# Two shifted-window transformer layers over 32 images of 192 channels

A Trainium2 kernel in raw Bass, and a series of changes to it. Each change is traced through the code, then its result is given.

Each engine runs its own program. On PE, ACT, Vector and Pool, slots -8 to 3 fill a software pipeline, an image loop of 32 trips runs slots 4 to 19, and slots 20 to 27 drain it. Sync loads `x_img` and stores `y_img`. Pool reorders pixels into windows and normalises, PE transposes and multiplies fp16 high and low parts, ACT evacuates PSUM and evaluates exp and Gelu, and Vector computes statistics, low parts and residuals. The order comes from counting semaphores: `when` waits for `it * COUNT[name] + (n + 1 + AHEAD[name] + CREDIT)`, so a step and an image name one exact count. PE shares `ps_tr` among several transposes, and `take_tr` makes each of them wait for the reader that the call before recorded in `tr_reader`.

## The inputs

The reference program's inputs, by name, type and shape:

~~~text
x: float32 [32, 192, 32, 32]
L0_conv_qkv_w: float32 [192, 576]
L0_conv_qkv_b: float32 [576]
L0_conv_proj_w: float32 [192, 192]
L0_conv_proj_b: float32 [192]
L0_conv_rel_bias: float32 [225, 12]
L0_conv_norm1_g: float32 [192]
L0_conv_norm1_b: float32 [192]
L0_conv_norm2_g: float32 [192]
L0_conv_norm2_b: float32 [192]
L0_conv_fc1_w: float32 [192, 768]
L0_conv_fc1_b: float32 [768]
L0_conv_fc2_w: float32 [768, 192]
L0_conv_fc2_b: float32 [192]
L1_conv_gamma1: float32 [192]
L1_conv_beta1: float32 [192]
L1_conv_w_qkv: float32 [192, 576]
L1_conv_b_qkv: float32 [576]
L1_conv_w_proj: float32 [192, 192]
L1_conv_b_proj: float32 [192]
L1_conv_gamma2: float32 [192]
L1_conv_beta2: float32 [192]
L1_conv_w_fc1: float32 [192, 768]
L1_conv_b_fc1: float32 [768]
L1_conv_w_fc2: float32 [768, 192]
L1_conv_b_fc2: float32 [192]
~~~

## The kernel

This version passes the check below. Parts that the changes do not touch are left out, as marked.

~~~python
from contextlib import ExitStack
import concourse.bass as bass
from concourse import mybir
F32 = mybir.dt.float32
F16 = mybir.dt.float16
BF16 = mybir.dt.bfloat16
ALU = mybir.AluOpType
ACT = mybir.ActivationFunctionType
AX = mybir.AxisListType
IMAGES, C, SIDE = 32, 192, 32
HEADS, HD = 12, 16
PAIRS = HEADS // 2
WS, SHIFT = 8, 4
WIN = WS * WS
TOK = 2 * WIN
TILES = SIDE * SIDE // TOK
LAYERS = 2
STEPS = LAYERS * TILES
GROUP = 4
PHASES = STEPS // GROUP
HID = 4 * C
HC = HID // 128
CB = 64
WSCALE = 64.0
UNSCALE = 1.0 / WSCALE
QSCALE = HD ** -0.5
VW = HD + 1
CREDIT = 4
FIRST, LAST = 4, 4 + STEPS
EPS = 1e-5
KINDS = 4
REGIONS = 4
def visit(n):
    layer, group = ((1, 1), (0, 1), (1, 0), (0, 0))[n // GROUP % PHASES]
    return layer, group * GROUP + n % GROUP
def visit_in_layer(n):
    layer, _ = visit(n)
    return (n + (0 if layer else GROUP)) // (2 * GROUP) * GROUP + n % GROUP
def mlp_phase(s):
    return (s - FIRST) // GROUP - 1, (s - FIRST) % GROUP
def window_pieces(t):
    i, jp = t // 2, t % 2
    rows = [(0, WS, WS * i + SHIFT)] if i < 3 else [(0, SHIFT, SIDE - SHIFT), (SHIFT, SHIFT, 0)]
    cols = [(0, 2, 0, WS, SHIFT)] if jp == 0 else [
        (0, 1, 0, WS, 2 * WS + SHIFT), (1, 1, 0, SHIFT, SIDE - SHIFT), (1, 1, SHIFT, SHIFT, 0)]
    return [(w0, nw, r0, nr, c0, nc, row, col) for r0, nr, row in rows for w0, nw, c0, nc, col in cols]
def box_pairs(t, tile_view, image_view):
# ... lines 48 to 50 left out
    for w0, nw, r0, nr, c0, nc, row, col in window_pieces(t):
        if nw == 2:
            for k in range(2):
                out.append((tv[:, k, :, r0:r0 + nr, :],
                            iv[:, k, row:row + nr, col:col + 2 * WS].rearrange("p r (w c) -> p w r c", w=2)))
        else:
            out.append((tv[:, :, w0, r0:r0 + nr, c0:c0 + nc], iv[:, :, row:row + nr, col:col + nc]))
    return out
def swin_program(nc, x, layers, rel_bias, ident_in, q_mask_in, k_mask_in, out):
    H2 = C // 2
    with ExitStack() as ctx:
        def sb(name, shape, dt):
            return ctx.enter_context(nc.sbuf_tensor(name, shape, dt))
        def sem(name):
            return ctx.enter_context(nc.semaphore(name))
        banks = [ctx.enter_context(nc.psum_tensor(f"bank{i}", [128, 512], F32)) for i in range(4)]
        ps_s = ctx.enter_context(nc.psum_tensor("ps_s", [128, 2, 512], F32))
        ps_t = ctx.enter_context(nc.psum_tensor("ps_t", [128, 2, 512], F32))
# ... lines 69 to 94 left out
        b_fc1 = [sb(f"b_fc1{l}", [128, HC], F32) for l in range(LAYERS)]
        x_img = sb("x_img", [H2, 2, SIDE * SIDE], F32)
        x_win = sb("x_win", [H2, 2, SIDE * SIDE], F32)
        y_img = sb("y_img", [H2, 2, SIDE * SIDE], F32)
# ... lines 99 to 124 left out
        hid = sb("hid", [128, 2, GROUP * TOK], F32)
        hid16 = sb("hid16", [128, 2, HC, GROUP * TOK], F16)
        const_in = [sem(f"const_in{i}") for i in range(3)]
        norm_in = [sem(f"norm_in{l}") for l in range(LAYERS)]
        w_in = [sem(f"w_in{j}") for j in range(4 * LAYERS)]
        folded = sem("folded")
        made = sem("made")
        dve_chain = sem("dve_chain")
        tables = sem("tables")
        pool_chain = sem("pool_chain")
        COUNT = {name: STEPS for name in (
            "bn1a bn1b bn1 ln1b ln1 hi1 lo1 tr1 xt_done qk_mm v_mm mask_set qk_hi qk_lo v_hi v_lo tqk q_evac "
            "k_evac s_mm max_done shift exp_done tp p_hi p_lo pv o_evac inv_done o_norm o_hi o_lo to ot_done "
            "pr resid1 bn2a bn2b bn2 ln2b ln2 hi2 lo2 tr2 ht_done fc2 resid2").split()}
        AHEAD = dict.fromkeys(COUNT, GROUP)
        COUNT |= {name: PHASES * HC for name in ("fc1", "gelu", "h_hi", "h_lo")}
        AHEAD |= {name: HC for name in ("fc1", "gelu", "h_hi", "h_lo")}
        COUNT |= {name: TILES for name in ("xtr", "x_in", "otr", "y_ready")}
        AHEAD |= {name: 0 for name in ("xtr", "x_in", "otr", "y_ready")}
        COUNT["exp_loaded"], AHEAD["exp_loaded"] = PHASES, 1
        S = {name: sem(name) for name in COUNT}
        x_loaded = sem("x_loaded")
        x_ordered = sem("x_ordered")
        y_stored = sem("y_stored")
        def when(eng, it, name, n):
            eng.wait_ge(S[name], it * COUNT[name] + (n + 1 + AHEAD[name] + CREDIT))
        def stream(n, which):
            layer, t = visit(n)
            return x_tok[:, t, :] if layer else (x_new, x_mid)[which][:, t % GROUP, :]
        def run(eng, slot):
            for s in range(-2 * GROUP, FIRST):
                slot(0, s, lambda n: n >= -GROUP)
            with eng.Fori(0, IMAGES) as it:
                for s in range(FIRST, LAST):
                    slot(it, s, lambda n: True)
            for s in range(LAST, STEPS + GROUP + 8):
                slot(IMAGES - 1, s, lambda n: n < STEPS + GROUP)
        def v_places(n, par, w, part):
            src = ps_v[w * WIN:(w + 1) * WIN, 0:C].rearrange("p (g a d) -> p g a d", a=2, d=HD)[:, :, par]
            return src, v_blk[par * 64:par * 64 + 64, n % 2, part, :, par, w, 0:HD]
        block = ctx.enter_context(nc.Block())
        A, B = slice(CB, C), slice(0, CB)
        @block.sync
        def _(sp):
            sp.sem_inc(y_stored, 16)
            span = 2 * WS - 1
            def twice(v, a, n):
                return bass.AP(tensor=v.tensor, offset=v.offset + a, ap=[[0, 2], [n, CB], [1, n]])
            def column(v, a):
                return v[a:a + 128].rearrange("(c a) -> c a", a=1)
            for l, L in enumerate(layers):
                for i, name in enumerate(("g1", "b1", "g2", "b2")):
                    sp.dma_start(cols[:, l, i, 0:1], column(L[name], CB)).then_inc(norm_in[l], 16)
                    sp.dma_start(cols[:, l, i, 1:2], twice(L[name], 0, 1)).then_inc(norm_in[l], 16)
                for k, (name, n) in enumerate((("wqkv", 3 * C), ("wproj", C), ("wfc1", HID), ("wfc2", 0))):
                    j = 4 * l + k
                    if j >= 2:
                        sp.wait_ge(made, j)
                    if n:
                        sp.dma_start(stage[:, j % 2, 0, 0:n], L[name][A, :]).then_inc(w_in[j], 16)
                        sp.dma_start(stage[:, j % 2, 1, 0:n], twice(L[name], 0, n)).then_inc(w_in[j], 16)
                    else:
                        sp.dma_start(stage[:, j % 2].rearrange("p a n -> p (a n)")[:, 0:HC * C]
                                     .rearrange("p (m c) -> p m c", m=HC),
                                     L[name].rearrange("(m p) c -> p m c", p=128)).then_inc(w_in[j], 16)
                    if k == 0:
                        for i, (bias, m) in enumerate((("bqkv", 3 * C), ("bproj", C), ("bfc2", C))):
                            o = (0, 3 * C, 4 * C)[i]
                            sp.dma_start(row[:, o:o + m], L[bias].rearrange("(a c) -> a c", a=1)).then_inc(w_in[j], 16)
                        sp.dma_start(vcol[:, 0:1], column(L["bqkv"], 2 * C + CB)).then_inc(w_in[j], 16)
                        sp.dma_start(vcol[:, 1:2], twice(L["bqkv"], 2 * C, 1)).then_inc(w_in[j], 16)
                    if k == 2:
                        sp.dma_start(b_fc1[l][:, :], L["bfc1"].rearrange("(m p) -> p m", p=128),
                                     allow_slow_non_contiguous=True).then_inc(w_in[j], 16)
                    if j == 0:
                        sp.dma_start(ident[:, :], ident_in).then_inc(const_in[0], 16)
                        sp.dma_start(x_img[:, :, :], x[0].rearrange("(k p) h w -> p k (h w)", k=2)).then_inc(x_loaded, 16)
                    if j == 1:
                        for w in range(2):
                            for qr in range(WS):
                                src = bass.AP(tensor=rel_bias.tensor, offset=rel_bias.offset + qr * span * HEADS,
                                              ap=[[HEADS, WS], [span * HEADS, WS], [1, WS * HEADS]])
                                p0 = w * WIN + qr * WS
                                sp.dma_start(rel[p0:p0 + WS, :, :].rearrange("p (a b) h -> p a (b h)", a=WS), src)\
                                    .then_inc(const_in[2], 16)
                        sp.dma_start(q_mask[:, :], q_mask_in).then_inc(const_in[1], 16)
                        sp.dma_start(k_mask[:, :, :], k_mask_in).then_inc(const_in[1], 16)
            def next_image(it):
                sp.wait_ge(x_ordered, 2 * it + 2)
                following = (it + 1) % IMAGES
                sp.dma_start(x_img[:, :, :], x[following if isinstance(it, int) else sp.snap(following)]
                             .rearrange("(k p) h w -> p k (h w)", k=2)).then_inc(x_loaded, 16)
            def store(image):
                sp.dma_start(out[image].rearrange("(k p) h w -> p k (h w)", k=2), y_img[:, :, :])\
                    .then_inc(y_stored, 16)
            next_image(0)
            with sp.Fori(1, IMAGES) as it:
                next_image(it)
                when(sp, it, "y_ready", GROUP - 1)
                store(sp.snap(it - 1))
            when(sp, IMAGES - 1, "y_ready", TILES + GROUP - 1)
            store(IMAGES - 1)
            sp.wait_ge(y_stored, 16 * (IMAGES + 1))
            sp.wait_ge(x_loaded, 16 * (IMAGES + 1))
        W_DMAS = [7, 2, 3, 1]
        @block.tensor
        def _(pe):
            mm = nc.tensor.matmul
            for name in ("tr1", "qk_mm", "v_mm", "tqk", "s_mm", "shift", "tp", "pv", "to", "pr", "tr2", "fc1", "fc2",
                         "xtr", "otr"):
                pe.sem_inc(S[name], CREDIT)
            for l in range(LAYERS):
                sA1, sB1 = cols[:, l, 1, 0:1], cols[0:CB, l, 1, 1:2]
                sA2, sB2 = cols[:, l, 3, 0:1], cols[0:CB, l, 3, 1:2]
                pe.wait_ge(norm_in[l], 16 * 8)
                pe.wait_ge(w_in[4 * l], 16 * W_DMAS[0])
                pe.wait_ge(made, 1 + 4 * l)
                mm(ps_qk[0:1, 0:2 * C], sA1, stage[:, 0, 0, 0:2 * C], start=True, stop=False)
                mm(ps_qk[0:1, 0:2 * C], sB1, stage[0:CB, 0, 1, 0:2 * C], start=False, stop=True)
                for j, cs in enumerate((slice(2 * C + CB, 3 * C), slice(2 * C, 2 * C + CB))):
                    m = cs.stop - cs.start
                    mm(ps_v[0:m, j:j + 1], stage[:, 0, 0, cs], sA1, start=True, stop=False)
                    last = mm(ps_v[0:m, j:j + 1], stage[0:CB, 0, 1, cs], sB1, start=False, stop=True)
                last.then_inc(folded, 1)
                pe.wait_ge(w_in[4 * l + 1], 16 * W_DMAS[1])
                pe.wait_ge(made, 2 + 4 * l)
                mm(ps_o[0:1, 0:C], vcol[:, 0:1], stage[:, 1, 0, 0:C], start=True, stop=False)
                mm(ps_o[0:1, 0:C], vcol[0:CB, 1:2], stage[0:CB, 1, 1, 0:C], start=False, stop=True).then_inc(folded, 1)
                pe.wait_ge(w_in[4 * l + 2], 16 * W_DMAS[2])
                for m in range(HC):
                    cs = slice(m * 128, (m + 1) * 128)
                    mm(ps_s[:, 0, m:m + 1], stage[:, 0, 0, cs], sA2, start=True, stop=False)
                    last = mm(ps_s[:, 0, m:m + 1], stage[0:CB, 0, 1, cs], sB2, start=False, stop=True)
                last.then_inc(folded, 1)
            pe.wait_ge(made, 1 + 4 * LAYERS)
            pe.wait_ge(tables, 1)
            def slot(it, s, live):
                def ge(name, n):
                    when(pe, it, name, n)
                def take_tr(reader, n):
                    ge(*tr_reader)
                    tr_reader[:] = [reader, n]
                def contract(dst, w, lhs_tile, n0, n1, last_block=1, bias=None):
                    if bias is not None:
                        mm(dst, bias_ones[:, :], bias, start=True, stop=False)
                    for i, (blk, part) in enumerate(((0, 0), (2, 0), (0, 1), (1, 2), (last_block, 3))):
                        last = mm(dst, lhs_tile(blk), w[:, part, n0:n1], start=(i == 0 and bias is None), stop=(i == 4))
                    return last
                def transpose3(dst16, src):
                    nc.tensor.transpose(dst16[:, 0:TOK], src[:, 0, A], ident16[:, :])
                    for part in range(2):
                        nc.tensor.transpose(dst16[part * CB:(part + 1) * CB, TOK:2 * TOK], src[:, part, B], ident16[:, :])
                    return nc.tensor.transpose(dst16[:, 2 * TOK:3 * TOK], src[:, 1, A], ident16[:, :])
                def x_transpose(n):
                    layer, t = visit(n)
                    take_tr("x_in", visit_in_layer(n))
                    if t % GROUP == 0:
                        pe.wait_ge(x_ordered, 2 * (it + (n + GROUP) // STEPS) + t // GROUP + 1)
                    for k in range(2):
                        last = nc.tensor.transpose(ps_tr[:, k * H2:(k + 1) * H2], x_win[:, k, t * TOK:(t + 1) * TOK],
                                                   ident[0:H2, 0:H2])
                    last.then_inc(S["xtr"], 1)
                def norm1_transpose(n):
                    take_tr("xt_done", n)
                    if s == FIRST:
                        ge("y_ready", -1)
                    ge("lo1", n)
                    transpose3(ps_tr16, xs[:, 0, n % 2]).then_inc(S["tr1"], 1)
                def qk_product(n):
                    layer, t = visit(n)
                    ge("resid1", n - 4)
                    ge("xt_done", n)
                    contract(ps_qk[:, 0:2 * C], w_qkv[layer], lambda b: xt[:, n % 2, b, :], 0, 2 * C,
                             last_block=3).then_inc(S["qk_mm"], 1)
                def v_product(n):
                    layer, t = visit(n)
                    if in_v is not None:
                        ge("resid2", in_v)
                    else:
                        ge("v_lo", n - 1)
                    contract(ps_v[:, 0:C], w_qkv[layer], lambda b: xt[:, n % 2, b, :], 2 * C, 3 * C)\
                        .then_inc(S["v_mm"], 1)
# ... lines 307 to 317 left out
                def scores(n):
# ... lines 319 to 325 left out
                    if layer == 0:
                        for par in range(2):
                            mm(ps_s[:, par, 0:PAIRS * WIN], pair_ident[:, :], bias_tab[:, par, :, :],
                               start=True, stop=False, skip_group_check=True)
                    else:
                        pe.nop(nofuse=True)
                    for g in range(PAIRS):
                        for w in range(2):
                            for par in range(2):
                                rows = slice(par * 64, par * 64 + 64)
                                tok = slice(w * WIN, (w + 1) * WIN)
                                last = mm(ps_s[w * WIN:(w + 1) * WIN, par, g * WIN:(g + 1) * WIN],
                                          qt[rows, n % 2, g, tok], kt[rows, n % 2, g, tok],
                                          start=(layer == 1 and g == 0), stop=False, skip_group_check=True)
                    last.then_inc(S["s_mm"], 1)
                def shift_scores(n):
                    ge("max_done", n)
                    for par in range(2):
                        last = mm(ps_s[:, par, 0:PAIRS * WIN].rearrange("p (g k) -> p g k", g=PAIRS), neg_ident[:, :],
                                  smax[:, n % 2, par, :].unsqueeze(2).broadcast_to([128, PAIRS, WIN]),
                                  start=False, stop=True, skip_group_check=True)
                    last.then_inc(S["shift"], 1)
                def p_transpose(n):
                    if not live(n + 1):
                        ge("p_lo", n - 1)
                    ge("exp_done", n)
                    for g in range(PAIRS):
                        last = nc.tensor.transpose(ps_t[:, g // 3, (g % 3) * TOK:(g % 3 + 1) * TOK],
                                                   p_tok[:, n % 2, g].rearrange("p a k -> p (a k)"), ident[:, :])
                    last.then_inc(S["tp"], 1)
# ... lines 356 to 365 left out
                def o_transpose(n):
                    q, at = mlp_phase(s - 1)
                    if q >= -1 and at == 1:
                        ge("resid2", q * GROUP + 1)
                    ge("o_lo", n)
                    transpose3(ps_o16, os[:, n % 2]).then_inc(S["to"], 1)
                def projection(n):
                    layer, t = visit(n)
                    if live(n + 3):
                        ge("qk_lo", n + 3)
                    else:
                        ge("resid1", n - 1)
                    ge("ot_done", n)
                    contract(ps_qk[:, 0:C], w_proj[layer], lambda b: ot[:, n % 2, b, :], 0, C, bias=b_out[layer][:, 0, :])\
                        .then_inc(S["pr"], 1)
                def norm2_transpose(n):
                    take_tr("ht_done", n)
                    ge("lo2", n)
                    transpose3(ps_tr16, xs[:, 1, n % 2]).then_inc(S["tr2"], 1)
# ... lines 385 to 396 left out
                def mlp_out(n, bank):
                    layer, t = visit(n)
                    tok = slice((t % GROUP) * TOK, (t % GROUP + 1) * TOK)
                    if n % GROUP == 0:
                        ge("h_lo", p * HC + HC - 1)
                    mm(bank[:, 0:C], bias_ones[:, :], b_out[layer][:, 1, :], start=True, stop=False)
                    for m in range(HC):
                        for i, (hs, ws) in enumerate(((0, 0), (0, 1), (1, 0))):
# ... lines 405 to 407 left out
                def y_transpose(n):
                    layer, t = visit(n)
                    take_tr("y_ready", visit_in_layer(n))
                    ge("resid2", n)
                    for k in range(2):
                        last = nc.tensor.transpose(ps_tr[0:H2, k * TOK:(k + 1) * TOK], x_tok[:, t, k * H2:(k + 1) * H2],
                                                   ident[:, :])
                    last.then_inc(S["otr"], 1)
# ... lines 416 to 418 left out
                hid_slot, out_slot = mlp and place == 0, mlp and place > 0
                in_v = p * GROUP + (0, 0, 2, 3)[place] if out_slot else None
                last_block = out_slot and visit(p * GROUP)[0] == 1
                x_due = live(s + 4) and visit(s + 4)[0] == 0
# ... lines 423 to 470 left out
                if live(s):
                    shift_scores(s)
            tr_reader = ["x_in", -1]
            run(pe, slot)
        @block.scalar
        def _(act):
# ... lines 477 to 480 left out
            act.wait_ge(made, 1 + 4 * LAYERS)
            def slot(it, s, live):
                def ge(name, n):
                    when(act, it, name, n)
                def x_evac(n):
                    ge("xtr", visit_in_layer(n))
                    copy(stream(n, 0), ps_tr[:, 0:C], ACT.Copy).then_inc(S["x_in"], 1)
                def norm2_hi(n):
                    ge("ln2", n)
                    ge("tr2", n - 2)
                    copy(xs[:, 1, n % 2, 0, :], xn[:, 1, n % 2, :], ACT.Copy).then_inc(S["hi2"], 1)
                def xt_evac(n):
                    ge("tr1", n)
                    copy(xt[:, n % 2, 0:3].rearrange("p b t -> p (b t)"), ps_tr16[:, 0:3 * TOK], ACT.Copy)
                    copy(xt[0:CB, n % 2, 3, :], ps_tr16[0:CB, TOK:2 * TOK], ACT.Copy)\
                        .then_inc(S["xt_done"], 1)
                def ht_evac(n):
                    ge("tr2", n)
                    copy(ht[:, n // GROUP % 2, :, (n % GROUP) * TOK:(n % GROUP + 1) * TOK],
                         ps_tr16[:, 0:3 * TOK].rearrange("p (b t) -> p b t", b=3), ACT.Copy).then_inc(S["ht_done"], 1)
                def qk_hi(n):
                    ge("qk_mm", n)
                    for i, places in enumerate((slice(0, 2), slice(0, 3, 2))):
                        src = ps_qk[:, i * C:(i + 1) * C].rearrange("p (h d) -> p h d", d=HD).unsqueeze(2)
                        last = copy(qk[:, n % 2, i * HEADS:(i + 1) * HEADS, places, :],
                                    src.broadcast_to([128, HEADS, 2, HD]), ACT.Copy, scale=UNSCALE)
                    last.then_inc(S["qk_hi"], 1)
                def v_hi(n):
                    ge("v_mm", n)
                    for par in range(2):
                        for w in range(2):
                            src, dst = v_places(n, par, w, 0)
                            last = copy(dst, src, ACT.Copy, scale=UNSCALE)
                    last.then_inc(S["v_hi"], 1)
                def k_evac(n):
                    ge("tqk", n)
                    copy(kt[:, n % 2].rearrange("p g t -> p (g t)"), ps_t16[1][:, 0:PAIRS * TOK], ACT.Copy)\
                        .then_inc(S["k_evac"], 1)
                def exp(n):
                    ge("shift", n)
                    nc.scalar.activation(p_tok[:, n % 2].rearrange("p g a k -> p a g k"),
                                         ps_s[:, :, 0:PAIRS * WIN].rearrange("p a (g k) -> p a g k", g=PAIRS),
                                         ACT.Exp).then_inc(S["exp_done"], 1)
                def p_hi(n):
                    ge("tp", n)
                    copy(pt[:, n % 2, 0].rearrange("p (b g) t -> p b (g t)", b=2), ps_t[:, :, 0:3 * TOK], ACT.Copy)\
                        .then_inc(S["p_hi"], 1)
                def o_evac(n):
                    ge("pv", n)
                    for w in range(2):
                        rows = slice(w * WIN, (w + 1) * WIN)
                        src = ps_o[rows, 0:4 * PAIRS * VW].rearrange("p (h w d) -> p h w d", w=2, d=VW)[:, :, w]
                        last = copy(o_raw[rows, n % 2], src, ACT.Copy)
                    last.then_inc(S["o_evac"], 1)
                def gelu(m):
                    layer, _ = visit(p * GROUP)
                    u = p * HC + m
                    ge("fc1", u)
                    ge("h_lo", u - 2)
                    nc.scalar.activation(hid[:, u % 2, :], ps_s[:, u % 2, :], ACT.Gelu, bias=b_fc1[layer][:, m:m + 1],
                                         scale=UNSCALE).then_inc(S["gelu"], 1)
                def load_exp():
                    ge("exp_loaded", p - 1)
                    nc.scalar.activation(spare[:, :], half[0:1, :], ACT.Exp).then_inc(S["exp_loaded"], 1)
                def y_evac(n):
                    layer, t = visit(n)
                    ge("otr", visit_in_layer(n))
                    if t == 0:
                        act.wait_ge(y_stored, it * 16 + 16)
                    tile = ps_tr[0:H2, 0:2 * TOK].rearrange("p (k t) -> p k t", k=2)
                    for win, img in box_pairs(t, tile, y_img[:, :, :]):
                        last = copy(img, win, ACT.Copy)
                    last.then_inc(S["y_ready"], 1)
# ... lines 554 to 603 left out
        def _(dve):
            v = nc.vector
            for name in ("bn1a", "bn1b", "bn1", "qk_lo", "v_lo", "q_evac", "max_done", "p_lo", "inv_done",
                         "ot_done", "resid1", "bn2a", "bn2b", "bn2", "lo2", "h_lo", "resid2"):
                dve.sem_inc(S[name], CREDIT)
            steps = [0]
            def link(ins):
                steps[0] += 1
                ins.then_inc(dve_chain, 1)
                dve.wait_ge(dve_chain, steps[0])
            v.memset(xt[CB:128, :, 3, :], 1.0)
            link(v.memset(bias_ones[:, :], 0.0))
# ... lines 616 to 623 left out
            for par in range(2):
                for r in range(2):
                    v.memset(v_blk[par * 64:par * 64 + 64, r, 0, :, par, :, HD:VW], 1.0)
            dve.wait_ge(const_in[0], 16)
            for w in range(2):
                v.tensor_tensor(pair_ident[:, w * WIN:(w + 1) * WIN], ident[:, 0:WIN], ident[:, WIN:TOK], ALU.add)
            link(v.tensor_copy(ident16[:, :], ident[:, :]))
            v.tensor_scalar(neg_ident[:, :], ident[:, :], -1.0, None, ALU.mult).then_inc(made, 1)
            def split(hi, lo, src):
                link(v.tensor_copy(hi, src))
                link(v.tensor_tensor(lo, src, hi, ALU.subtract))
            def make_weight(w, place, n, gain, q_cols=0):
                for ab in range(2):
                    for c0, c1, s in ((0, q_cols, WSCALE * QSCALE), (q_cols, n, WSCALE)):
                        if c1 > c0:
                            src, dst = stage[:, place, ab, c0:c1], scaled[:, ab, c0:c1]
                            if gain is None:
                                link(v.tensor_scalar(dst, src, s, None, ALU.mult))
                            else:
                                link(v.tensor_scalar(dst, src, gain[:, ab:ab + 1], s, ALU.mult, ALU.mult))
                    split(w[:, 2 * ab, 0:n], w[:, 2 * ab + 1, 0:n], scaled[:, ab, 0:n])
            for l in range(LAYERS):
                dve.wait_ge(norm_in[l], 16 * 8)
                dve.wait_ge(w_in[4 * l], 16 * W_DMAS[0])
                make_weight(w_qkv[l], 0, 3 * C, cols[:, l, 0, :], q_cols=C)
                dve.wait_ge(folded, 3 * l + 1)
                link(v.tensor_tensor(row[:, 0:2 * C], row[:, 0:2 * C], ps_qk[0:1, 0:2 * C], ALU.add))
                link(v.tensor_scalar(row[:, 0:C], row[:, 0:C], WSCALE * QSCALE, None, ALU.mult))
# ... lines 652 to 657 left out
                v.tensor_tensor(vcol[0:CB, 1:2], vcol[0:CB, 1:2], ps_v[0:CB, 1:2], ALU.add).then_inc(made, 1)
                dve.wait_ge(w_in[4 * l + 1], 16 * W_DMAS[1])
                make_weight(w_proj[l], 1, C, None)
                dve.wait_ge(folded, 3 * l + 2)
                link(v.tensor_tensor(rowsum[:, 0:C], row[:, 3 * C:4 * C], ps_o[0:1, 0:C], ALU.add))
                v.tensor_copy(rowsum[:, C:2 * C], row[:, 4 * C:5 * C]).then_inc(made, 1)
                dve.wait_ge(w_in[4 * l + 2], 16 * W_DMAS[2])
                make_weight(w_fc1[l], 0, HID, cols[:, l, 2, :])
                dve.wait_ge(folded, 3 * l + 3)
                v.tensor_tensor(b_fc1[l][:, :], b_fc1[l][:, :], ps_s[:, 0, 0:HC], ALU.add).then_inc(made, 1)
                dve.wait_ge(w_in[4 * l + 3], 16 * W_DMAS[3])
                flat = stage[:, 1].rearrange("p a n -> p (a n)")[:, 0:HC * C]
                flat2 = scaled[:, :, :].rearrange("p a n -> p (a n)")[:, 0:HC * C]
                link(v.tensor_scalar(flat2, flat, WSCALE, None, ALU.mult))
                split(w_fc2[l][:, 0].rearrange("p m c -> p (m c)"), w_fc2[l][:, 1].rearrange("p m c -> p (m c)"), flat2)
                link(v.tensor_scalar(rowsum[:, :], rowsum[:, :], WSCALE, None, ALU.mult))
                link(v.tensor_copy(row16[:, :], rowsum[:, :]))
                link(v.tensor_copy(b_out[l][0:1, :, :].rearrange("p a c -> p (a c)"), row16[:, :]))
                v.tensor_tensor(b_out[l][32:33, :, :].rearrange("p a c -> p (a c)"), rowsum[:, :], row16[:, :],
                                ALU.subtract).then_inc(made, 1)
            def slot(it, s, live):
                def ge(name, n):
                    when(dve, it, name, n)
                def statistics(n, which):
                    a = "12"[which]
                    layer, _ = visit(n)
                    if which == 1:
                        ge("resid1", n)
                    elif layer == 0:
                        ge("x_in", visit_in_layer(n))
                    elif n >= STEPS - GROUP or s >= FIRST:
                        ge("resid2", n - 3 * GROUP)
                    v.bn_stats(bn6[:, which, n % 2, :], stream(n, which)).then_inc(S[f"bn{a}a"], 1)
                def mean_variance(n, which):
                    a = "12"[which]
                    ge(f"bn{a}a", n)
                    dve.nop(nofuse=True)
                    v.bn_aggr(mv[:, which, n % 2, :], bn6[:, which, n % 2, :]).then_inc(S[f"bn{a}b"], 1)
                def centre(n, which):
                    a, r = "12"[which], n % 2
                    ge(f"bn{a}b", n)
                    ge(("hi1", "ln2")[which], n - 2)
                    dve.nop(nofuse=True)
                    v.tensor_scalar(nmean[:, which, r:r + 1], mv[:, which, r, 0:1], -1.0, None, ALU.mult)
                    v.tensor_scalar(vare[:, which, r:r + 1], mv[:, which, r, 1:2], EPS, None, ALU.add)\
                        .then_inc(S["bn" + a], 1)
                def norm_lo(n):
                    ge("hi2", n)
                    v.tensor_tensor(xs[:, 1, n % 2, 1, :], xn[:, 1, n % 2, :], xs[:, 1, n % 2, 0, :],
                                    ALU.subtract).then_inc(S["lo2"], 1)
                def qk_lo(n):
                    ge("qk_hi", n)
                    for i, place in enumerate((2, 1)):
                        heads = slice(i * HEADS, (i + 1) * HEADS)
                        last = v.scalar_tensor_tensor(
                            out=qk[:, n % 2, heads, place, :],
                            in0=ps_qk[:, i * C:(i + 1) * C].rearrange("p (h d) -> p h d", d=HD), scalar=UNSCALE,
                            in1=qk[:, n % 2, heads, 0, :], op0=ALU.mult, op1=ALU.subtract)
                    last.then_inc(S["qk_lo"], 1)
                def v_lo(n):
                    ge("v_hi", n)
                    for par in range(2):
                        for w in range(2):
                            src, dst = v_places(n, par, w, 1)
                            last = v.scalar_tensor_tensor(out=dst, in0=src, scalar=UNSCALE,
                                                          in1=v_places(n, par, w, 0)[1],
                                                          op0=ALU.mult, op1=ALU.subtract)
                    last.then_inc(S["v_lo"], 1)
                def q_evac(n):
                    ge("tqk", n)
                    v.tensor_copy(qt[:, n % 2].rearrange("p g t -> p (g t)"), ps_t16[0][:, 0:PAIRS * TOK])\
                        .then_inc(S["q_evac"], 1)
                def row_max(n):
                    ge("s_mm", n)
                    v.tensor_reduce(smax[:, n % 2], ps_s[:, :, 0:PAIRS * WIN].rearrange("p a (g k) -> p a g k", g=PAIRS),
                                    AX.X, ALU.max).then_inc(S["max_done"], 1)
                def p_lo(n):
                    ge("p_hi", n)
                    v.tensor_tensor(pt[:, n % 2, 1].rearrange("p (b g) t -> p b (g t)", b=2), ps_t[:, :, 0:3 * TOK],
                                    pt[:, n % 2, 0].rearrange("p (b g) t -> p b (g t)", b=2), ALU.subtract)\
                        .then_inc(S["p_lo"], 1)
                def inverse_sums(n):
                    ge("o_evac", n)
                    v.reciprocal(o_inv[:, n % 2, :], o_raw[:, n % 2, :, HD]).then_inc(S["inv_done"], 1)
                def ot_evac(n):
                    ge("to", n)
                    v.tensor_copy(ot[:, n % 2].rearrange("p b t -> p (b t)"), ps_o16[:, 0:3 * TOK])\
                        .then_inc(S["ot_done"], 1)
                def residual(n, src, out, old, product, done):
                    ge(product, n)
                    v.scalar_tensor_tensor(out=out, in0=src, scalar=UNSCALE, in1=old,
                                           op0=ALU.mult, op1=ALU.add).then_inc(S[done], 1)
                def attention_residual(n):
                    residual(n, ps_qk[:, 0:C], stream(n, 1), stream(n, 0), "pr", "resid1")
                def mlp_residual(n, bank):
                    residual(n, bank[:, 0:C], x_tok[:, visit(n)[1], :], stream(n, 1), "fc2", "resid2")
                def hidden_lo(m):
                    u = p * HC + m
                    ge("gelu", u)
                    ge("h_hi", u)
                    v.tensor_tensor(hid16[:, 1, m, :], hid[:, u % 2, :], hid16[:, 0, m, :], ALU.subtract)\
                        .then_inc(S["h_lo"], 1)
# ... lines 760 to 799 left out
                if mlp and place == 1:
                    mlp_residual(p * GROUP + 1, ps_o)
                norms = [(n, which) for n, which in ((s - 3, 1), (s + 3, 0))
                         if live(n) and not (hid_slot and which == 0)]
                for n, which in norms:
                    statistics(n, which)
                for n, which in norms:
                    mean_variance(n, which)
                for n, which in norms:
                    centre(n, which)
            run(dve, slot)
        @block.gpsimd
        def _(pool):
            g_ = nc.gpsimd
            for name in ("mask_set", "ln1b", "ln1", "hi1", "lo1", "o_norm", "o_hi", "o_lo", "ln2b", "ln2", "h_hi"):
                pool.sem_inc(S[name], CREDIT)
            def order_tile(t):
                for win, img in box_pairs(t, x_win[:, :, t * TOK:(t + 1) * TOK], x_img[:, :, :]):
                    last = g_.tensor_scalar(win, img, 1.0, 0.0, ALU.mult, ALU.add)
                if t % GROUP == GROUP - 1:
                    last.then_inc(x_ordered, 1)
            ORDERED = {4: (0, 1), 5: (2, 3), 12: (4, 5, 6), 13: (7,)}
            def order_tiles(it, s):
                if ORDERED[s][0] % GROUP == 0:
                    when(pool, it, "xtr", ORDERED[s][0] + GROUP - 1)
                if s == FIRST:
                    pool.wait_ge(x_loaded, it * 16 + 32)
                pool.nop(nofuse=True)
                for t in ORDERED[s]:
                    order_tile(t)
# ... lines 830 to 833 left out
            def link(ins):
                steps[0] += 1
                ins.then_inc(pool_chain, 1)
                pool.wait_ge(pool_chain, steps[0])
# ... lines 838 to 852 left out
            pool.wait_ge(made, 1 + 4 * LAYERS)
            def slot(it, s, live):
                def ge(name, n):
                    when(pool, it, name, n)
                def set_mask(n):
                    layer, t = visit(n)
                    kind = 2 * (t // 2 == 3) + t % 2 if layer == 0 else KINDS
                    ge("tqk", n - 2)
                    pool.nop(nofuse=True)
                    g_.tensor_scalar(qk[:, n % 2, HEADS:2 * HEADS, 3, 0:REGIONS],
                                     k_mask[:, kind, :].unsqueeze(1).broadcast_to([128, HEADS, REGIONS]),
                                     1.0, 0.0, ALU.mult, ALU.add).then_inc(S["mask_set"], 1)
                def scale(n, which):
                    a, r = "12"[which], n % 2
                    ge("bn" + a, n)
                    pool.nop(nofuse=True)
                    g_.tensor_tensor(rstd[:, which, r:r + 1], vare[:, which, r:r + 1], half[:, :], ALU.pow)\
                        .then_inc(S[f"ln{a}b"], 1)
                def apply(n, which):
                    a, r = "12"[which], n % 2
                    ge(f"ln{a}b", n)
                    ge("lo" + a, n - 2)
                    pool.nop(nofuse=True)
                    g_.tensor_scalar(xn[:, which, r, :], stream(n, which), nmean[:, which, r:r + 1],
                                     rstd[:, which, r:r + 1], ALU.add, ALU.mult).then_inc(S["ln" + a], 1)
                    if which == 0:
                        ge("tr1", n - 2)
                        pool.nop(nofuse=True)
                        g_.tensor_scalar(xs[:, 0, r, 0, :], stream(n, 0), nmean[:, 0, r:r + 1], rstd[:, 0, r:r + 1],
                                         ALU.add, ALU.mult).then_inc(S["hi1"], 1)
                def o_norm(n):
                    ge("inv_done", n)
                    for dst, done in ((o_tok[:, n % 2, :], "o_norm"), (os[:, n % 2, 0, :], "o_hi")):
                        g_.tensor_tensor(dst.rearrange("p (h d) -> p h d", d=HD), o_raw[:, n % 2, :, 0:HD],
                                         o_inv[:, n % 2, :].unsqueeze(2).broadcast_to([128, HEADS, HD]), ALU.mult)\
                            .then_inc(S[done], 1)
                def o_lo(n):
                    ge("o_hi", n)
                    g_.tensor_tensor(os[:, n % 2, 1, :], o_tok[:, n % 2, :], os[:, n % 2, 0, :], ALU.subtract)\
                        .then_inc(S["o_lo"], 1)
                def norm1_lo(n):
                    ge("hi1", n)
                    g_.tensor_tensor(xs[:, 0, n % 2, 1, :], xn[:, 0, n % 2, :], xs[:, 0, n % 2, 0, :],
                                     ALU.subtract).then_inc(S["lo1"], 1)
                def hidden_hi(m):
                    u = p * HC + m
                    ge("gelu", u)
                    pool.nop(nofuse=True)
                    g_.tensor_scalar(hid16[:, 0, m, :], hid[:, u % 2, :], 1.0, 0.0, ALU.mult, ALU.add)\
                        .then_inc(S["h_hi"], 1)
# ... lines 903 to 929 left out
                if s in ORDERED:
                    order_tiles(it, s)
            run(pool, slot)
_BLOCKS = [
# ... lines 934 to 940 left out
def _constants(np):
# ... lines 942 to 944 left out
    q_mask[np.arange(TOK), np.tile(2 * (r >= SHIFT) + (c >= SHIFT), 2)] = 1.0
# ... lines 946 to 956 left out
def kernel(**inputs):
    import numpy as _np
    import concourse.bacc as _bacc
    from concourse import mybir as _mybir
    from concourse.bass_utils import run_bass_kernel_spmd as _run
    nc = _bacc.Bacc("TRN2", target_bir_lowering=False, num_devices=1)
    ident, q_mask, k_mask = _constants(_np)
    given = {k: inputs[k] for k in inputs} | {"const_ident": ident, "const_q_mask": q_mask, "const_k_mask": k_mask}
    arrays, args = {}, {}
    for name, a in given.items():
        a = _np.ascontiguousarray(a)
        arrays[f"in_{name}_dram"] = a
        args[name] = nc.dram_tensor(f"in_{name}_dram", a.shape, _mybir.dt.from_np(a.dtype), kind="ExternalInput").ap()
    out = nc.dram_tensor("out_0_dram", (IMAGES, C, SIDE, SIDE), _mybir.dt.float32, kind="ExternalOutput").ap()
# ... lines 971 to 976 left out
~~~

## The check

Each version is built for the chip and then run in the instruction-level simulator with its race detector on. The run must end, and the outputs must be finite and agree with the reference within bounds. A version can fail by a data race (a PSUM bank conflict among them), a semaphore race, a deadlock, NaN or inf, wrong values, a read of memory that it has not written, or a refusal by the build. The simulator fills memory that was never written with NaN and refuses most reads of bytes that still belong to an earlier tile.

## Change 1, to the kernel above

~~~diff
--- before.py
+++ after.py
@@ -154,7 +154,7 @@
         def run(eng, slot):
             for s in range(-2 * GROUP, FIRST):
                 slot(0, s, lambda n: n >= -GROUP)
-            with eng.Fori(0, IMAGES) as it:
+            for it in range(0, IMAGES):
                 for s in range(FIRST, LAST):
                     slot(it, s, lambda n: True)
             for s in range(LAST, STEPS + GROUP + 8):
@@ -212,16 +212,16 @@
             def next_image(it):
                 sp.wait_ge(x_ordered, 2 * it + 2)
                 following = (it + 1) % IMAGES
-                sp.dma_start(x_img[:, :, :], x[following if isinstance(it, int) else sp.snap(following)]
+                sp.dma_start(x_img[:, :, :], x[following if isinstance(it, int) else (following)]
                              .rearrange("(k p) h w -> p k (h w)", k=2)).then_inc(x_loaded, 16)
             def store(image):
                 sp.dma_start(out[image].rearrange("(k p) h w -> p k (h w)", k=2), y_img[:, :, :])\
                     .then_inc(y_stored, 16)
             next_image(0)
-            with sp.Fori(1, IMAGES) as it:
+            for it in range(1, IMAGES):
                 next_image(it)
                 when(sp, it, "y_ready", GROUP - 1)
-                store(sp.snap(it - 1))
+                store((it - 1))
             when(sp, IMAGES - 1, "y_ready", TILES + GROUP - 1)
             store(IMAGES - 1)
             sp.wait_ge(y_stored, 16 * (IMAGES + 1))
@@ -262,8 +262,8 @@
                 def ge(name, n):
                     when(pe, it, name, n)
                 def take_tr(reader, n):
-                    ge(*tr_reader)
-                    tr_reader[:] = [reader, n]
+                    when(pe, tr_reader[2] if len(tr_reader) > 2 else it, tr_reader[0], tr_reader[1])
+                    tr_reader[:] = [reader, n, it]
                 def contract(dst, w, lhs_tile, n0, n1, last_block=1, bias=None):
                     if bias is not None:
                         mm(dst, bias_ones[:, :], bias, start=True, stop=False)
~~~

The image loops in `run` and in the sync block become Python `range` loops, the `sp.snap` calls go, and `take_tr` stores `it` with each reader and waits with the stored value. Two things are to be checked: whether the first `take_tr` of each image waits for the count that the preceding reader of `ps_tr` reaches, and whether integer `following` and `it - 1` select the right slices of `x` and `out`.

`run` now writes out slots -8..3 with image 0, slots 4..19 with images 0..31 and slots 20..27 with 31. Python therefore reaches the `take_tr` calls in the order in which PE meets them, and `tr_reader` holds the name, step and image of the call before. An entry `y_ready`, n = 7, stored in image k asks for 8k + 7 + 1 + 0 + 4 = 8k + 12, also when it is used in image k + 1. That is the count which its `y_evac` produces, and `if s == FIRST: ge("y_ready", -1)` gives 8(k + 1) + 4, the same number. The starting entry has two members, so the first call uses its own `it`, 0. Every later `take_tr` wait names the reader of a transpose already issued.

In the sync block `next_image(0)` loads `x[1]`; trips 1..31 load `x[2]`..`x[31]` and then `x[0]`, since 32 % 32 = 0. `store((it - 1))` writes `out[0]`..`out[30]`, and the last `store` writes `out[31]`. With the initial load and `sp.sem_inc(y_stored, 16)`, both closing waits for 16 * 33 = 528 are met.

Verdict: it passes the check.

Result: the version passed the check.

## Change 2, to the kernel above

~~~diff
--- before.py
+++ after.py
@@ -691,12 +691,11 @@
                 def mean_variance(n, which):
                     a = "12"[which]
                     ge(f"bn{a}a", n)
-                    dve.nop(nofuse=True)
                     v.bn_aggr(mv[:, which, n % 2, :], bn6[:, which, n % 2, :]).then_inc(S[f"bn{a}b"], 1)
                 def centre(n, which):
                     a, r = "12"[which], n % 2
                     ge(f"bn{a}b", n)
-                    ge(("hi1", "ln2")[which], n - 2)
+                    ge("ln" + a, n - 2)
                     dve.nop(nofuse=True)
                     v.tensor_scalar(nmean[:, which, r:r + 1], mv[:, which, r, 0:1], -1.0, None, ALU.mult)
                     v.tensor_scalar(vare[:, which, r:r + 1], mv[:, which, r, 1:2], EPS, None, ALU.add)\
~~~

The `dve.nop` between the wait and `bn_aggr` in `mean_variance` is removed, and `centre` waits on `ln1` instead of `hi1` for the first norm. Two things are to be checked: whether every Pool read of `nmean[:, 0, r:r + 1]` for step `n - 2` has finished before `centre` rewrites it, and whether `bn_aggr` starts only after the `bn_stats` write of `bn6` has landed.

`apply(n, 0)` issues two Pool instructions that read `nmean[:, 0, r:r + 1]`. The first writes `xn` and increments `ln1`. The second, behind `ge("tr1", n - 2)`, writes `xs` and increments `hi1`. `centre` of step n rewrites the slot r = n % 2 that step n - 2 used. For n = -2, in the fill, its `ln1` threshold is -4 + 1 + 4 + 4 = 5, which is reached when the first instruction of step -4 completes. The second may then still be waiting to start or be running. `ge("bn1b", n)` counts Vector's own `bn_aggr` and says nothing about Pool. Vector's write of `nmean` is therefore unordered with the second read, and `xs` of step -4 can be formed with the mean of step -2. The second norm has one such read, which `ln2` does mark.

`bn_stats` carries the `bn1a` or `bn2a` increment itself, and `ge(f"bn{a}a", n)` still precedes `bn_aggr`; the removed `nop` touched no memory. That place holds, but the rewrite of `nmean` is a data race.

Verdict: it fails with a data race.

Result: the version failed with a data race.

~~~text
RaceCondition: Single-core race (core 0)
WRITE(nmean) without proper synchronization with prior op READ(nmean) which is Pool instruction #101, but this WRITE is only synchronized with Pool instructions through #100.
Prior Instruction I-6475 :  PL TensorScalarPtr out=[dt.float16@xs_set:[[1536, 128], [1, 192]]] in=[dt.float32@x_new_set:[[768, 128], [1, 192]], dt.float32@nmean_set:[[4, 128], [1, 1]], dt.float32@rstd_set:[[4, 128], [1, 1]]] op0=AluOpType.add reverse0=False op1=AluOpType.mult reverse1=False apply_transpose=False is_tensor_scalar_addr=False is_scalar_tensor_tensor=False is_tensor_tensor_scan=False negate_second_output=False  update:S[hi1]++1
[cut]
~~~

## Change 3, on top of change 1

~~~diff
--- before.py
+++ after.py
@@ -218,7 +218,7 @@
                 sp.dma_start(out[image].rearrange("(k p) h w -> p k (h w)", k=2), y_img[:, :, :])\
                     .then_inc(y_stored, 16)
             next_image(0)
-            for it in range(1, IMAGES):
+            with sp.Fori(1, IMAGES) as it:
                 next_image(it)
                 when(sp, it, "y_ready", GROUP - 1)
                 store((it - 1))
@@ -262,8 +262,8 @@
                 def ge(name, n):
                     when(pe, it, name, n)
                 def take_tr(reader, n):
-                    when(pe, tr_reader[2] if len(tr_reader) > 2 else it, tr_reader[0], tr_reader[1])
-                    tr_reader[:] = [reader, n, it]
+                    ge(*tr_reader)
+                    tr_reader[:] = [reader, n]
                 def contract(dst, w, lhs_tile, n0, n1, last_block=1, bias=None):
                     if bias is not None:
                         mm(dst, bias_ones[:, :], bias, start=True, stop=False)
~~~

The sync block's image loop becomes an `sp.Fori` again with unsnapped indices, and `take_tr` again waits with the current `it`, while `run` stays a Python `range`. Two things are to be checked: whether the first `take_tr` of each image waits for a count its recorded reader can reach before PE proceeds, and whether unsnapped `following` and `it - 1` address the right images in every iteration.

`tr_reader` is one Python list, and `run` is a `range`, so image 1's first `take_tr` finds the entry that image 0's slots left. `ge(*tr_reader)` combines that n with the current `it`, 1, which puts the threshold one whole `COUNT[name]` too high. `last_block` is true in slots 17..19, because `mlp_phase(19)` is (2, 3) and `visit(8)` is in layer 1; there `y_transpose` records up to `visit_in_layer(11)` = 7. At `s == FIRST`, `norm1_transpose` thus asks `y_ready` for 8 + 7 + 1 + 0 + 4 = 20. Image 0 supplies 8 increments on the 4 of `CREDIT`, which is 12.

A further `y_ready` needs ACT's `y_evac`, which waits for `otr` from a `y_transpose` that PE issues behind this wait. ACT itself stops in `xt_evac` on `tr1`, which `norm1_transpose` increments only after the wait. PE and ACT wait for each other.

In the sync block `following` and `it - 1` are expressions of the loop value, lowered to register operations in each trip. They give 2..31, 0 and 0..30, so that place holds; PE still stops in image 1.

Verdict: it deadlocks.

Result: the version deadlocked.

~~~text
DeadlockException: Deadlock detected!
simulate(): machine quiescent with 10 timeline(s) still parked — deadlock:
  Core 0: ACT waits for PE, PE waits for ACT.
  The program has branches, so an instruction said to be still to come may never run.
  Core 0: ACT is stuck at I-76883 (Activation, kernel.py:494): tr1 (Sem125) is 29 and must be >= 30. PE I-3399 (Matmult, kernel.py:277) would add 1, but comes 4 instructions after I-3395, where PE is stuck; 495 more instructions would add to it.
  Core 0: PE is stuck at I-3395 (EventSemaphore, just before kernel.py:274): y_ready (Sem172) is 12 and must be >= 20. ACT I-77073 (Activation, kernel.py:552) would add 1, but comes 126 instructions after I-76883, where ACT is stuck; 251 more instructions would add to it.
[cut]
~~~

## Change 4, on top of change 1

~~~diff
--- before.py
+++ after.py
@@ -154,7 +154,7 @@
         def run(eng, slot):
             for s in range(-2 * GROUP, FIRST):
                 slot(0, s, lambda n: n >= -GROUP)
-            for it in range(0, IMAGES):
+            for it in range(IMAGES):
                 for s in range(FIRST, LAST):
                     slot(it, s, lambda n: True)
             for s in range(LAST, STEPS + GROUP + 8):
@@ -218,7 +218,7 @@
                 sp.dma_start(out[image].rearrange("(k p) h w -> p k (h w)", k=2), y_img[:, :, :])\
                     .then_inc(y_stored, 16)
             next_image(0)
-            for it in range(1, IMAGES):
+            with sp.Fori(1, IMAGES) as it:
                 next_image(it)
                 when(sp, it, "y_ready", GROUP - 1)
                 store((it - 1))
~~~

The sync block's image loop becomes an `sp.Fori` again, with its image indices passed without `sp.snap`, and `range(0, IMAGES)` in `run` is written `range(IMAGES)`. Two things are to be checked: whether `out[image]` in `store` addresses image `it - 1` in every iteration when given the unsnapped expression, and whether `x[following]` in `next_image` likewise addresses image `(it + 1) % IMAGES`.

`store((it - 1))` runs inside `sp.Fori(1, IMAGES)`. Its index is an expression of the loop value, of the same sort as `2 * it + 2`, which `sp.wait_ge(x_ordered, 2 * it + 2)` takes without a snap. Such an expression is lowered to register operations for the instruction that uses it, and its one user, the `dma_start`, stands in the same trip. No value built from it outlives the back edge, so trips 1..31 write `out[0]`..`out[30]`, and `store(IMAGES - 1)` writes `out[31]`. The wait before it asks `y_ready` for 8 * it + 8, which covers the eight tiles of image it - 1, entries 8 * it - 4 to 8 * it + 3.

`next_image` has two branches that now give the same `following`. The call with 0 indexes `x[1]` with an integer; trips 1..31 compute (it + 1) % 32, which is 2..31 and then 0. Loads total 33 and meet the closing 16 * 33. `range(IMAGES)` yields 0..31, so PE's stored images in `tr_reader` remain plain integers with the same counts.

Verdict: it passes the check.

Result: the version passed the check.

## Change 5, to the kernel above

~~~diff
--- before.py
+++ after.py
@@ -691,7 +691,6 @@
                 def mean_variance(n, which):
                     a = "12"[which]
                     ge(f"bn{a}a", n)
-                    dve.nop(nofuse=True)
                     v.bn_aggr(mv[:, which, n % 2, :], bn6[:, which, n % 2, :]).then_inc(S[f"bn{a}b"], 1)
                 def centre(n, which):
                     a, r = "12"[which], n % 2
~~~

The `dve.nop` that stands between the wait on `bn1a` or `bn2a` and `bn_aggr` in `mean_variance` is removed. Two things are to be checked: whether that wait still holds `bn_aggr` until the `bn_stats` write of `bn6` has landed, and whether `centre` of step `n - 2` has finished reading the `mv` slot before `bn_aggr` rewrites it.

`statistics` attaches the `bn1a` or `bn2a` increment to `v.bn_stats` itself, and `ge(f"bn{a}a", n)` asks for `it * 16 + n + 1 + 4 + 4`, the count that this step's instruction brings. The Trainium skill's PSUM page says that an update attached to an engine instruction fires on its completion, so the count means that `bn6` is written. The wait still stands before `v.bn_aggr` in Vector's program. Its VectorE page says that a semaphore removes a stale same-engine read; the `nop` read and wrote nothing, so its absence takes no order away.

`bn_aggr` of step n rewrites `mv[:, which, n % 2, :]`, which `centre` of step n - 2 read for `nmean` and `vare`. Both readers are Vector instructions of an earlier slot, and Vector's queue is strict FIFO by the PSUM page. `bn_stats` of step n lies behind them on that queue, and its completion is what `bn_aggr` waits for. The old statistics are read before the slot changes, and step n - 1 uses the other slot.

Verdict: it passes the check.

Result: the version passed the check.
